# Experts block: deeper chunk pipeline (LEAD 4, five-slot rings) with the router steps of the next batch rescheduled

A Trainium2 kernel in raw Bass, reviewed for correctness before it was run.

## The reference

~~~python
import numpy as np
import jax
import jax.numpy as jnp
def _softmax(x, axis=-1):
    return jax.nn.softmax(x, axis=axis)
def _gelu(x):
    return jax.nn.gelu(x, approximate=True)
def _silu(x):
    return jax.nn.silu(x)
def _sigmoid(x):
    return jax.nn.sigmoid(x)
def _layernorm(x, axis=-1, eps=1e-05):
    m = jnp.mean(x, axis=axis, keepdims=True)
    v = jnp.var(x, axis=axis, keepdims=True)
    return (x - m) / jnp.sqrt(v + eps)
def _scatter_add(tgt, idx, src, axis=0):
    return tgt.at[idx].add(src)
def _segment_sum(src, seg, n):
    return jax.ops.segment_sum(src, seg, n)
kernel_name = 'mk_sandwich_d1_jaxref_r8_233588'
def setup_inputs(seed: int=0):
    np.random.seed(seed)
    _w = jnp.asarray
    def _L0_attn_setup():
        import jax, jax.numpy as jnp
        import numpy as np
        B, S, H = (2, 256, 128)
        NQ, NKV, HD, RANK = (16, 4, 64, 8)
        THETA = 10000.0
        LORA_SCALE = 16 / RANK
        ATTN_SCALE = 1.0 / np.sqrt(HD)
        def _lora_proj(x, W, A, Bm):
            return x @ W.T + x @ A.T @ Bm.T * LORA_SCALE
        def _rope(x, cos_h, sin_h):
            x1, x2 = (x[..., ::2], x[..., 1::2])
            return jnp.concatenate([x1 * cos_h - x2 * sin_h, x1 * sin_h + x2 * cos_h], axis=-1)
        def _forward(x, Wq, Wk, Wv, Wo, qA, qB, kA, kB, vA, vB, oA, oB):
            b, s, _ = x.shape
            q = _lora_proj(x, Wq, qA, qB).reshape(b, s, NQ, HD).transpose(0, 2, 1, 3)
            k = _lora_proj(x, Wk, kA, kB).reshape(b, s, NKV, HD).transpose(0, 2, 1, 3)
            v = _lora_proj(x, Wv, vA, vB).reshape(b, s, NKV, HD).transpose(0, 2, 1, 3)
            inv_freq = 1.0 / THETA ** (jnp.arange(0, HD, 2, dtype=jnp.float32) / HD)
            freqs = jnp.arange(s, dtype=jnp.float32)[:, None] * inv_freq[None, :]
            cos_h = jnp.cos(freqs)[None, None]
            sin_h = jnp.sin(freqs)[None, None]
            q = _rope(q, cos_h, sin_h)
            k = _rope(k, cos_h, sin_h)
            rep = NQ // NKV
            k = jnp.repeat(k, rep, axis=1)
            v = jnp.repeat(v, rep, axis=1)
            attn = jax.nn.softmax(jnp.einsum('bhqd,bhkd->bhqk', q, k) * ATTN_SCALE, axis=-1)
            out = jnp.einsum('bhqk,bhkd->bhqd', attn, v)
            out = out.transpose(0, 2, 1, 3).reshape(b, s, NQ * HD)
            return _lora_proj(out, Wo, oA, oB)
        key = jax.random.key(seed)
        ks = jax.random.split(key, 14)
        n = lambda k, shape, s: jax.random.normal(k, shape, jnp.float32) * s
        return {'x': n(ks[0], (B, S, H), 1.0), 'Wq': n(ks[1], (NQ * HD, H), 0.02), 'Wk': n(ks[2], (NKV * HD, H), 0.02), 'Wv': n(ks[3], (NKV * HD, H), 0.02), 'Wo': n(ks[4], (H, NQ * HD), 0.02), 'qA': n(ks[5], (RANK, H), 0.05), 'qB': n(ks[6], (NQ * HD, RANK), 0.05), 'kA': n(ks[7], (RANK, H), 0.05), 'kB': n(ks[8], (NKV * HD, RANK), 0.05), 'vA': n(ks[9], (RANK, H), 0.05), 'vB': n(ks[10], (NKV * HD, RANK), 0.05), 'oA': n(ks[11], (RANK, NQ * HD), 0.05), 'oB': n(ks[12], (H, RANK), 0.05)}
    _L0_attn_in = _L0_attn_setup()
    def _L0_ffn_setup():
        import jax, jax.numpy as jnp
        import numpy as np
        B, S, D = (4, 64, 128)
        E, K, H = (64, 8, 32)
        ES, HS = (2, 256)
        key = jax.random.key(seed)
        ks = jax.random.split(key, 8)
        scale = 0.02
        rn = lambda k, shape, s: jax.random.normal(k, shape, jnp.float32) * s
        return {'x': rn(ks[0], (B, S, D), 1.0), 'router_w': rn(ks[1], (D, E), scale), 'router_b': jnp.zeros((E,), jnp.float32), 'w1': rn(ks[2], (E, D, H), scale), 'b1': jnp.zeros((E, H), jnp.float32), 'w2': rn(ks[3], (E, H, D), scale), 'b2': jnp.zeros((E, D), jnp.float32), 'sw1': rn(ks[4], (ES, D, HS), scale), 'sb1': jnp.zeros((ES, HS), jnp.float32), 'sw2': rn(ks[5], (ES, HS, D), scale), 'sb2': jnp.zeros((ES, D), jnp.float32)}
    _L0_ffn_in = _L0_ffn_setup()
    _d = {'L0_attn_x': _L0_attn_in['x'], 'L0_attn_Wq': _L0_attn_in['Wq'], 'L0_attn_Wk': _L0_attn_in['Wk'], 'L0_attn_Wv': _L0_attn_in['Wv'], 'L0_attn_Wo': _L0_attn_in['Wo'], 'L0_attn_qA': _L0_attn_in['qA'], 'L0_attn_qB': _L0_attn_in['qB'], 'L0_attn_kA': _L0_attn_in['kA'], 'L0_attn_kB': _L0_attn_in['kB'], 'L0_attn_vA': _L0_attn_in['vA'], 'L0_attn_vB': _L0_attn_in['vB'], 'L0_attn_oA': _L0_attn_in['oA'], 'L0_attn_oB': _L0_attn_in['oB'], 'L0_ffn_router_w': _L0_ffn_in['router_w'], 'L0_ffn_router_b': _L0_ffn_in['router_b'], 'L0_ffn_w1': _L0_ffn_in['w1'], 'L0_ffn_b1': _L0_ffn_in['b1'], 'L0_ffn_w2': _L0_ffn_in['w2'], 'L0_ffn_b2': _L0_ffn_in['b2'], 'L0_ffn_sw1': _L0_ffn_in['sw1'], 'L0_ffn_sb1': _L0_ffn_in['sb1'], 'L0_ffn_sw2': _L0_ffn_in['sw2'], 'L0_ffn_sb2': _L0_ffn_in['sb2']}
    _x0 = _d['L0_attn_x']
    _d['L0_attn_x'] = jax.random.normal(jax.random.fold_in(jax.random.key(seed), 1), (16, 512, 128), dtype=_x0.dtype)
    del _x0
    return _d
def reference(L0_attn_x, L0_attn_Wq, L0_attn_Wk, L0_attn_Wv, L0_attn_Wo, L0_attn_qA, L0_attn_qB, L0_attn_kA, L0_attn_kB, L0_attn_vA, L0_attn_vB, L0_attn_oA, L0_attn_oB, L0_ffn_router_w, L0_ffn_router_b, L0_ffn_w1, L0_ffn_b1, L0_ffn_w2, L0_ffn_b2, L0_ffn_sw1, L0_ffn_sb1, L0_ffn_sw2, L0_ffn_sb2):
    def _L0_attn_ref(x, Wq, Wk, Wv, Wo, qA, qB, kA, kB, vA, vB, oA, oB):
        import jax, jax.numpy as jnp
        import numpy as np
        B, S, H = (2, 256, 128)
        NQ, NKV, HD, RANK = (16, 4, 64, 8)
        THETA = 10000.0
        LORA_SCALE = 16 / RANK
        ATTN_SCALE = 1.0 / np.sqrt(HD)
        def _lora_proj(x, W, A, Bm):
            return x @ W.T + x @ A.T @ Bm.T * LORA_SCALE
        def _rope(x, cos_h, sin_h):
            x1, x2 = (x[..., ::2], x[..., 1::2])
            return jnp.concatenate([x1 * cos_h - x2 * sin_h, x1 * sin_h + x2 * cos_h], axis=-1)
        def _forward(x, Wq, Wk, Wv, Wo, qA, qB, kA, kB, vA, vB, oA, oB):
            b, s, _ = x.shape
            q = _lora_proj(x, Wq, qA, qB).reshape(b, s, NQ, HD).transpose(0, 2, 1, 3)
            k = _lora_proj(x, Wk, kA, kB).reshape(b, s, NKV, HD).transpose(0, 2, 1, 3)
            v = _lora_proj(x, Wv, vA, vB).reshape(b, s, NKV, HD).transpose(0, 2, 1, 3)
            inv_freq = 1.0 / THETA ** (jnp.arange(0, HD, 2, dtype=jnp.float32) / HD)
            freqs = jnp.arange(s, dtype=jnp.float32)[:, None] * inv_freq[None, :]
            cos_h = jnp.cos(freqs)[None, None]
            sin_h = jnp.sin(freqs)[None, None]
            q = _rope(q, cos_h, sin_h)
            k = _rope(k, cos_h, sin_h)
            rep = NQ // NKV
            k = jnp.repeat(k, rep, axis=1)
            v = jnp.repeat(v, rep, axis=1)
            attn = jax.nn.softmax(jnp.einsum('bhqd,bhkd->bhqk', q, k) * ATTN_SCALE, axis=-1)
            out = jnp.einsum('bhqk,bhkd->bhqd', attn, v)
            out = out.transpose(0, 2, 1, 3).reshape(b, s, NQ * HD)
            return _lora_proj(out, Wo, oA, oB)
        return _forward(x, Wq, Wk, Wv, Wo, qA, qB, kA, kB, vA, vB, oA, oB)
    def _L0_ffn_ref(x, router_w, router_b, w1, b1, w2, b2, sw1, sb1, sw2, sb2):
        import jax, jax.numpy as jnp
        import numpy as np
        B, S, D = (4, 64, 128)
        E, K, H = (64, 8, 32)
        ES, HS = (2, 256)
        b_, s_, d_ = x.shape
        xf = x.reshape(-1, d_)
        probs = jax.nn.softmax(xf @ router_w + router_b, axis=-1)
        tw, ti = jax.lax.top_k(probs, K)
        tw = tw / jnp.sum(tw, axis=-1, keepdims=True)
        def body(acc, p):
            W1, B1, W2, B2, e = p
            h = jax.nn.silu(xf @ W1 + B1) @ W2 + B2
            cw = jnp.sum(jnp.where(ti == e, tw, 0.0), axis=-1)
            return (acc + cw[:, None] * h, None)
        routed, _ = jax.lax.scan(body, jnp.zeros_like(xf), (w1, b1, w2, b2, jnp.arange(w1.shape[0])))
        def shared_mlp(W1, B1, W2, B2):
            return jax.nn.silu(xf @ W1 + B1) @ W2 + B2
        shared = jnp.sum(jax.vmap(shared_mlp)(sw1, sb1, sw2, sb2), axis=0)
        return (routed + shared).reshape(b_, s_, d_)
    x = L0_attn_x
    x = x + _layernorm(_L0_attn_ref(_layernorm(x, axis=-1), L0_attn_Wq, L0_attn_Wk, L0_attn_Wv, L0_attn_Wo, L0_attn_qA, L0_attn_qB, L0_attn_kA, L0_attn_kB, L0_attn_vA, L0_attn_vB, L0_attn_oA, L0_attn_oB), axis=-1)
    x = x + _layernorm(_L0_ffn_ref(_layernorm(x, axis=-1), L0_ffn_router_w, L0_ffn_router_b, L0_ffn_w1, L0_ffn_b1, L0_ffn_w2, L0_ffn_b2, L0_ffn_sw1, L0_ffn_sb1, L0_ffn_sw2, L0_ffn_sb2), axis=-1)
    return x
_drawn_inputs = setup_inputs
def setup_inputs(seed=0):
    import zlib
    import numpy as np
    out = dict(_drawn_inputs(seed))
    spreads = {'L0_ffn_router_b': (0.0, 0.1),
     'L0_ffn_b1': (0.0, 0.8),
     'L0_ffn_b2': (0.0, 0.1),
     'L0_ffn_sb1': (0.0, 0.1),
     'L0_ffn_sb2': (0.0, 0.1)}
    factors = {'L0_ffn_w1': 3.416, 'L0_ffn_w2': 3.12}
    for name, (base, spread) in spreads.items():
        noise = np.random.default_rng([zlib.crc32(name.encode()), seed]).standard_normal(out[name].shape)
        drawn = base * np.exp(spread * noise) if base else spread * noise
        out[name] = jnp.asarray(drawn.astype(out[name].dtype))
    for name, factor in factors.items():
        out[name] = (out[name] * factor).astype(out[name].dtype)
    return out
~~~

## The kernel before

This version passed the check below.

Parts that the change does not touch are left out, as marked.

~~~python
from contextlib import ExitStack
import concourse.bass as bass
from concourse import mybir
F32 = mybir.dt.float32
F32R = mybir.dt.float32r
ALU = mybir.AluOpType
ACT = mybir.ActivationFunctionType
AX_X = mybir.AxisListType.X
P = 128
NQ, NKV, HD, RANK = 16, 4, 64, 8
HALF = HD // 2
NE, EH, TOPK = 64, 32, 8
ES, HS = 2, 256
EPS = 1e-5
LORA_SCALE = 16 / RANK
QK_SCALE = HD ** -0.5
class Batch:
    def __init__(self, const, reg=None):
        self.const, self.reg = const, reg
        self.parity = const % 2
    def plus(self, n):
        return Batch(self.const + n, self.reg)
# ... lines 23 to 29 left out
def attention_block(nc, ctx, args, x1_dram):
    x, Wq, Wk, Wv, Wo, qA, qB, kA, kB, vA, vB, oA, oB, cos_t, sin_t, ident_d, sel_d = args
    NB, S, D = x.shape
    TT = S // P
    UNITS = NQ * TT
    GROUPS = UNITS // 4
    PAIRS = NQ // 2
    QKV = (NQ + 2 * NKV) * HD
    OCH = QKV // P
    PROJ = TT * (QKV // 512)
    assert D == P and S == 512 and NB % 2 == 0 and NB >= 4
    def sb(name, shape, dt=F32):
        return ctx.enter_context(nc.sbuf_tensor(name, shape, dt))
    def psum(name):
        return ctx.enter_context(nc.psum_tensor(name, [P, 512], F32))
    def sem(name):
        return ctx.enter_context(nc.semaphore(name))
# ... lines 47 to 64 left out
    INV_ROWS = 32 + NQ
# ... lines 66 to 149 left out
    JOBS = len(jobs)
    job_of = {job: j for j, job in enumerate(jobs)}
    assert max(job_at) < UNITS - 4
    PREP_PE = 1 + JOBS
    ATTEND_AT = {1: (0,), 2: (1,), 3: (2, 3)}
    PREP_STATS, PREP_NORM, PREP_X = 1, 5, 7
    POST_INV, POST_SCALE = 2, 3
    POST_PROJ = POST_SCALE + PAIRS
    POST_Y = POST_PROJ + PAIRS
    POST_NORM = [POST_Y + 6 + 2 * t for t in range(TT)]
    POST_SUM = POST_NORM[-1] + 2
    PER_POST_PE = 1 + PAIRS + 1
# ... lines 162 to 176 left out
    def _(sp):
# ... lines 178 to 199 left out
        def load_x_again(a):
            if a.has(1, 0):
                sp.wait_ge(x1_done, a.nth(1, 0))
            sp.dma_start(x_again[:], x_tiles[:, bass.ds(a.index() * TT, TT), :]).then_inc(x_again_loaded, 16)
        def slot(b, left=0, first=False):
            if left >= 2:
                load_x(b.plus(2))
# ... lines 207 to 214 left out
    @block.gpsimd
    def _(pool):
        nc.gpsimd.memset(minus_half[:], -0.5)
        nc.gpsimd.memset(eps[:], EPS).then_inc(ready_pool, 1)
        pool.wait_ge(ready_pool, 1)
        def rstd_of(which, b, stat, done, chain_value):
            pool.wait_ge(stat, b.nth(1, 1))
            nc.gpsimd.tensor_tensor(rstd[:, which, :], mean_var[:, which, :, 1], eps[:], ALU.add).then_inc(pool_chain, 1)
            pool.wait_ge(pool_chain, chain_value)
            nc.gpsimd.tensor_tensor(rstd[:, which, :], rstd[:, which, :], minus_half[:], ALU.pow).then_inc(done, 1)
        def rotate(c, n):
            heads = 8 if tile_and_columns(n)[1] < 2 else NKV
            c4 = rope_c[n % 2][:, 0:heads * HD].rearrange("p (h e i) -> p h e i", e=2, i=HALF)
            s4 = rope_s[n % 2][:, 0:heads * HD].rearrange("p (h e i) -> p h e i", e=2, i=HALF)
            pool.wait_ge(roped, c.nth(PROJ, n + 1))
            nc.gpsimd.tensor_tensor(c4[:, :, 0, :], c4[:, :, 0, :], s4[:, :, 1, :], ALU.subtract)
            nc.gpsimd.tensor_tensor(c4[:, :, 1, :], c4[:, :, 1, :], s4[:, :, 0, :], ALU.add).then_inc(rope_sum, 1)
        def slot(b, left=0, first=False):
            if left:
                rstd_of(0, b.plus(1), prep_stat, prep_rstd, 2 if first else b.nth(2, 1))
# ... lines 235 to 244 left out
    @block.scalar
    def _(act):
        act.wait_ge(set_pe, 1)
        nc.scalar.activation(lora_b[:, 0:4, :], ps_scores[0][0:RANK, :], ACT.Copy, scale=LORA_SCALE)
        nc.scalar.activation(lora_b[:, 4:8, :], ps_scores[1][0:RANK, :], ACT.Copy, scale=LORA_SCALE)
        nc.scalar.activation(lora_b[:, 8:12, :], ps_scores[2][0:RANK, :], ACT.Copy, scale=LORA_SCALE)
        nc.scalar.activation(lora_b[:, 12, :], ps_turned[0][0:RANK, 0:P], ACT.Copy, scale=LORA_SCALE).then_inc(set_act, 1)
        act.wait_ge(set_pe, 2)
        for n in range(3):
            for c0, c1, is_v in ((0, 512, False),) if n < 2 else ((0, 256, False), (256, 512, True)):
# ... lines 255 to 259 left out
        ins.then_inc(set_act, 1)
        act.wait_ge(set_pe, 3)
        nc.scalar.activation(wo_t[:, 0:4, :], ps_turned[1][:].rearrange("p (c d) -> p c d", c=4), ACT.Copy)
        nc.scalar.activation(wo_t[:, 4:8, :], ps_out[:].rearrange("p (c d) -> p c d", c=4), ACT.Copy).then_inc(set_act, 1)
        def x_hi(c):
            act.wait_ge(prep_pe, c.nth(PREP_PE, 1))
            nc.scalar.activation(xt_hi[:], ps_prep[:], ACT.Copy).then_inc(xt_hi_done, 1)
        def stack_hi(c, j, n):
            tt, col = tile_and_columns(n)
            cols = slice(tt * P, tt * P + P)
            act.wait_ge(prep_pe, c.nth(PREP_PE, 1 + j + 1))
            for s in range(2):
                rows = slice(s * HD, s * HD + HD)
# ... lines 273 to 280 left out
        def exp(b, u):
            head, qt = unit(u)
            act.wait_ge(maxed, b.nth(UNITS, u + 1))
            if b.has(UNITS, u - 3):
                act.wait_ge(turned, b.nth(UNITS, u - 3))
            nc.scalar.activation(probs[:, u % 4, :], bank_of(u)[:], ACT.Exp,
                                 bias=neg_max[:, u % 4:u % 4 + 1],
                                 accum_out=sums[b.parity][:, qt, head:head + 1]).then_inc(exped, 1)
        def copy_turned(b, u):
            g = u // 4
            act.wait_ge(turned, b.nth(UNITS, u + 1))
            if u % 4 == 0 and b.has(GROUPS, g - 1):
                act.wait_ge(attended, b.nth(GROUPS, g - 1))
            qo = u % 4 // 2 * P
            nc.scalar.activation(probs_t[g % 2][:, u % 2, :, qo:qo + P],
                                 ps_turned[u % 2][:].rearrange("p (k q) -> p k q", k=4), ACT.Copy).then_inc(turned_out, 1)
        def copy_out(b, pair):
            act.wait_ge(attended, b.nth(GROUPS, 2 * pair + 2))
            if b.has(PAIRS, pair + 1 - PAIRS):
                act.wait_ge(projected, b.nth(PAIRS, pair + 1 - PAIRS))
            nc.scalar.activation(o_t[:, pair, :], ps_out[:], ACT.Copy).then_inc(o_copied, 1)
        def inverse_hi(a):
            act.wait_ge(post_pe, a.nth(PER_POST_PE, 1))
            nc.scalar.activation(inv_split[0:NQ, :], ps_post[0:NQ, :], ACT.Copy).then_inc(inv_hi_done, 1)
        def copy_y(a):
            act.wait_ge(projected, a.nth(PAIRS, PAIRS))
            nc.scalar.activation(y_t[:], ps_post[:], ACT.Copy).then_inc(y_copied, 1)
        def slot(b, left=0, first=False):
            for u in range(UNITS):
                if u % 8 == 4 and (u >= 12 or not first):
# ... lines 311 to 336 left out
    def _(dve):
# ... lines 338 to 368 left out
        def rope_products(c, j, n):
# ... lines 370 to 380 left out
            nc.vector.tensor_tensor(rope_s[r][:, 0:width].rearrange("p (h i) -> p h i", i=HALF), src, sn,
                                    ALU.mult).then_inc(roped, 1)
        def stack_lo(c, n):
            tt, col = tile_and_columns(n)
# ... lines 385 to 416 left out
        def scale_out(a, pair):
            dve.wait_ge(post_pe, a.nth(PER_POST_PE, 2 + pair))
            dve.wait_ge(o_copied, a.nth(PAIRS, pair + 1))
            nc.vector.tensor_tensor(o_t[:, pair, :], o_t[:, pair, :], ps_post[:], ALU.mult).then_inc(scaled, 1)
        def y_stats(a):
            dve.wait_ge(post_pe, a.nth(PER_POST_PE, PER_POST_PE))
# ... lines 423 to 429 left out
        def residual(a):
            dve.wait_ge(post_dve, a.nth(TT, TT))
            dve.wait_ge(x_again_loaded, a.nth(16, 16))
            nc.vector.tensor_tensor(x1[:], x1[:], x_again[:], ALU.add).then_inc(x1_done, 1)
        def slot(b, left=0, first=False):
            for u in range(UNITS):
                if u + 3 < UNITS:
# ... lines 437 to 480 left out
    def _(pe):
        mm, turn = nc.tensor.matmul, nc.tensor.transpose
        pe.wait_ge(const_loaded, 64)
        pe.wait_ge(w_loaded, 12 * 16)
# ... lines 485 to 488 left out
        for o in range(OCH):
            out = ps_scores[o // 4][:, o % 4 * P:(o % 4 + 1) * P]
            mm(out, w_raw[:, o, :], ident[:], start=True, stop=False)
            last = mm(out, lora_a[:, lora_of(o), :], lora_b[:, o, :], start=False, stop=True)
        last.then_inc(set_pe, 1)
        for o in range(PAIRS):
            out = (ps_turned[1], ps_out)[o // 4][:, o % 4 * P:(o % 4 + 1) * P]
            mm(out, wo_raw[:, o * P:(o + 1) * P], ident[:], start=True, stop=False)
            last = mm(out, oa_raw[:, o * P:(o + 1) * P], lora_b[:, OCH, :], start=False, stop=True)
        last.then_inc(set_pe, 1)
        pe.wait_ge(set_dve, 3)
# ... lines 500 to 516 left out
        def do_job(c, j, job):
# ... lines 518 to 520 left out
            if job[0] == "proj":
                rows, cols = slice(tt * P, tt * P + P), slice(col * 512, col * 512 + 512)
                mm(ps_prep[:], xt_hi[:, rows], wqkv_hi[:, cols], start=True, stop=False)
                mm(ps_prep[:], xt_hi[:, rows], wqkv_lo[:, cols], start=False, stop=False)
                mm(ps_prep[:], xt_lo[:, rows], wqkv_hi[:, cols], start=False, stop=True).then_inc(prep_pe, 1)
            else:
                pe.wait_ge(rope_sum, c.nth(PROJ, n + 1))
# ... lines 528 to 530 left out
        def scores(b, u, left=1):
# ... lines 532 to 541 left out
            q = q_stack[b.parity][:, head, qt * P:(qt + 1) * P]
            mm(out[:], q, k_stack[b.parity][:, head // 4, 0, :], start=True, stop=False)
            mm(out[:], q, k_stack[b.parity][:, head // 4, 1, :], start=False, stop=True).then_inc(scored, 1)
        def turn_probs(b, u):
            pe.wait_ge(exped, b.nth(UNITS, u + 1))
# ... lines 547 to 551 left out
        def attend(b, g, k):
            pair, half = g // 2, g % 2
            if k == 0:
                pe.wait_ge(turned_out, b.nth(UNITS, 4 * g + 4))
                if half == 0 and b.has(PAIRS, pair):
                    pe.wait_ge(o_copied, b.nth(PAIRS, pair))
            for j in range(2):
                kv = (2 * pair + j) // 4
                last = mm(ps_out[HD * j:HD * j + HD, half * 256:half * 256 + 256],
                          v_sb[b.parity][:, k, kv * HD:(kv + 1) * HD], probs_t[g % 2][:, j, k, :],
                          start=(k == 0), stop=(k == 3))
# ... lines 563 to 571 left out
        def spread_inverse(a, pair):
            if pair == 0:
                pe.wait_ge(inv_lo_done, a.nth(1, 1))
            else:
                pe.wait_ge(scaled, a.nth(PAIRS, pair))
            mm(ps_post[:], sel[:, pair * P:(pair + 1) * P], inv_split[:], start=True, stop=True).then_inc(post_pe, 1)
        def project(a, pair):
            pe.wait_ge(scaled, a.nth(PAIRS, PAIRS))
            mm(ps_post[:], wo_t[:, pair, :], o_t[:, pair, :], start=(pair == 0), stop=(pair == PAIRS - 1)).then_inc(projected, 1)
        def turn_y(a):
            pe.wait_ge(y_copied, a.nth(1, 1))
            for t in range(TT):
                last = turn(ps_post[:, t * P:(t + 1) * P], y_t[:, t * P:(t + 1) * P], ident[:])
            last.then_inc(post_pe, 1)
        def slot(b, left=0, first=False):
            for u in range(UNITS):
                turn_probs(b, u)
# ... lines 589 to 592 left out
                if u >= 4 or not first:
                    for k in ATTEND_AT.get(u % 4, ()):
                        attend(b if u >= 4 else b.plus(-1), (u // 4 - 1) % GROUPS, k)
                if left and u == PREP_X - 1:
                    turn_x(b.plus(1))
                if left and u in job_at:
                    do_job(b.plus(1), *job_at[u])
                if not first:
# ... lines 601 to 612 left out
            do_job(c, j, job)
        for u in range(3):
            scores(c, u)
        slots(pe, slot)
        a = Batch(NB - 1)
        for k in range(4):
            attend(a, GROUPS - 1, k)
        inverse_rows(a)
        for pair in range(PAIRS):
            spread_inverse(a, pair)
        for pair in range(PAIRS):
            project(a, pair)
        turn_y(a)
def experts_block(nc, ctx, args, x1_dram, out):
    router_w, router_b, w1, b1, w2, b2, sw1, sb1, sw2, sb2, ident_d = args
    NB, S, D = x1_dram.shape
    TT = S // P
    EC = NE * EH // P
    EPC = P // EH
    SC = ES * HS // P
    CHUNKS = EC + SC
    assert D == P and CHUNKS % 4 == 0
    def sb(name, shape, dt=F32):
        return ctx.enter_context(nc.sbuf_tensor(name, shape, dt))
    def psum(name):
        return ctx.enter_context(nc.psum_tensor(name, [P, 512], F32))
    def sem(name):
        return ctx.enter_context(nc.semaphore(name))
    w1_sb = sb("w1_sb", [P, CHUNKS * P])
    w1_hi = sb("w1_hi", [P, CHUNKS * P], F32R)
    w1_lo = sb("w1_lo", [P, CHUNKS * P], F32R)
    w2_sb = sb("w2_sb", [P, CHUNKS, D])
    w2_hi = sb("w2_hi", [P, CHUNKS, D], F32R)
    w2_lo = sb("w2_lo", [P, CHUNKS, D], F32R)
    bias_rows = sb("bias_rows", [CHUNKS + ES, P])
    bias_cols = sb("bias_cols", [P, CHUNKS + ES])
    sb2_sum = sb("sb2_sum", [P, 1])
    b2_sb = sb("b2_sb", [P, D])
    b2_hi = sb("b2_hi", [P, D], F32R)
    b2_lo = sb("b2_lo", [P, D], F32R)
    router_sb = sb("router_sb", [P, NE])
    router_bias = sb("router_bias", [P, NE])
    spread_raw = sb("spread_raw", [P, EC * P])
    spread = sb("spread", [P, EC * P], F32R)
    ident2 = sb("ident2", [P, P])
    xe_in = sb("xe_in", [P, TT, D])
    xe_norm = sb("xe_norm", [P, TT, D])
    xe_t = sb("xe_t", [P, S])
    xe_hi = [sb(f"xe_hi{i}", [P, S], F32R) for i in range(2)]
    xe_lo = [sb(f"xe_lo{i}", [P, S], F32R) for i in range(2)]
    weight_t = [sb(f"weight_t{i}", [P, S], F32R) for i in range(2)]
    hidden = sb("hidden", [P, 4, S])
    gated = sb("gated", [P, 4, S])
    gated_hi = sb("gated_hi", [P, 4, S], F32R)
    gated_lo = sb("gated_lo", [P, 4, S], F32R)
    logits = sb("logits", [P, TT, NE])
    expo = sb("expo", [P, TT, NE])
    chosen = sb("chosen", [P, TT, NE])
    weights = sb("weights", [P, TT, NE])
    weight_split = sb("weight_split", [P, TT, 2, NE])
    top8 = sb("top8", [P, TT, TOPK])
    small = sb("small", [P, 5, TT])
    ye_t = sb("ye_t", [P, S])
    xe_again = sb("xe_again", [P, TT, D])
    out_sb = sb("out_sb", [P, TT, D])
    stats = sb("stats2", [P, 2, TT, 6])
    mean_var = sb("mean_var2", [P, 2, TT, 2])
    rstd = sb("rstd2", [P, 2, TT])
    minus_half = sb("minus_half2", [P, TT])
    eps = sb("eps2", [P, TT])
    ps_hidden = [psum(f"ps_hidden{i}") for i in range(2)]
    ps_weight = [psum(f"ps_weight{i}") for i in range(3)]
    ps_y = [psum(f"ps_y{i}") for i in range(2)]
    ps_prep = psum("ps_prep2")
    loaded_small = sem("loaded_small")
    loaded_w1 = sem("loaded_w1")
# ... lines 689 to 697 left out
    pool_chain2 = sem("pool_chain2")
    prep_pe2 = sem("prep_pe2")
    xe_copied = sem("xe_copied")
    split_dve = sem("split_dve")
    route_dve = sem("route_dve")
    route_exp = sem("route_exp")
    weight_ready = sem("weight_ready")
    up_done = sem("up_done")
    activated = sem("activated")
    weighted = sem("weighted")
    gated_hi_done = sem("gated_hi_done")
    gated_lo_done = sem("gated_lo_done")
    down_done = sem("down_done")
    ye_copied = sem("ye_copied")
    post_pe2 = sem("post_pe2")
    post_stat2 = sem("post_stat2")
    post_rstd2 = sem("post_rstd2")
    post_dve2 = sem("post_dve2")
    xe_again_loaded = sem("xe_again_loaded")
    out_done = sem("out_done")
    out_stored = sem("out_stored")
    N_STATS, N_OUT, N_TURN, N_SPLIT, R_LOGITS, R_SHIFT, R_EXP = 0, 2, 3, 4, 4, 5, 6
    R_PROBS, R_TOP, R_MATCH, R_PICK, R_WEIGH, R_LO, R_TURN, R_COPY = 8, 9, 10, 11, 12, 13, 14, 14
    Y_TURN, Y_STATS, Y_NORM, Y_SUM = 1, 3, 16, 18
    LEAD = 3
    PREP_PE = 3
    ROUTE = 11
    x1_tiles = x1_dram.rearrange("b (t p) d -> p (b t) d", p=P)
    out_tiles = out.rearrange("b (t p) d -> p (b t) d", p=P)
    block = ctx.enter_context(nc.Block())
    def slots(eng, slot):
        slot(Batch(0), first=True, left=NB - 1)
        slot(Batch(1), left=NB - 2)
        if NB > 4:
            with eng.Fori(0, NB // 2 - 2) as i:
                slot(Batch(2, i), left=2)
                slot(Batch(3, i), left=2)
        slot(Batch(NB - 2), left=1)
        slot(Batch(NB - 1), left=0)
    @block.sync
    def _(sp):
        sp.dma_start(xe_in[:], x1_tiles[:, 0:TT, :]).then_inc(xe_loaded, 16)
        sp.dma_start(ident2[:], ident_d).then_inc(loaded_small, 16)
        sp.dma_start(router_sb[:], router_w).then_inc(loaded_small, 16)
        sp.dma_start(router_bias[:], router_b.partition_broadcast(P)).then_inc(loaded_small, 16)
        sp.dma_start(bias_rows[0:EC, :], b1.rearrange("(c e) h -> c (e h)", e=EPC)).then_inc(loaded_small, 16)
        sp.dma_start(bias_rows[EC:CHUNKS, :], sb1.rearrange("e (c h) -> (e c) h", h=P)).then_inc(loaded_small, 16)
        sp.dma_start(bias_rows[CHUNKS:CHUNKS + ES, :], sb2).then_inc(loaded_small, 16)
        sp.dma_start(b2_sb[0:NE, :], b2).then_inc(loaded_small, 16)
        sp.dma_start(b2_sb[NE:2 * NE, :], b2).then_inc(loaded_small, 16)
        sp.dma_start(w1_sb[:, 0:EC * P].rearrange("d (e h) -> d e h", e=NE), w1.rearrange("e d h -> d e h")).then_inc(loaded_w1, 16)
        sp.dma_start(w1_sb[:, EC * P:CHUNKS * P].rearrange("d (e h) -> d e h", e=ES), sw1.rearrange("e d h -> d e h")).then_inc(loaded_w1, 16)
        sp.dma_start(w2_sb[:, 0:EC, :], w2.rearrange("(c e) h d -> (e h) c d", e=EPC)).then_inc(loaded_w2, 16)
        sp.dma_start(w2_sb[:, EC:CHUNKS, :], sw2.rearrange("e (c h) d -> h (e c) d", h=P)).then_inc(loaded_w2, 16)
        def load_x1(c):
            sp.wait_ge(norm_dve, c.nth(1, 0))
# ... lines 754 to 758 left out
        def store(a):
            sp.wait_ge(out_done, a.nth(1, 1))
            sp.dma_start(out_tiles[:, bass.ds(a.index() * TT, TT), :], out_sb[:]).then_inc(out_stored, 16)
        def slot(b, left=0, first=False):
            if left >= 2:
                load_x1(b.plus(2))
# ... lines 765 to 769 left out
        load_again(Batch(NB - 1))
        store(Batch(NB - 1))
        sp.wait_ge(out_stored, 16 * NB)
    @block.gpsimd
    def _(pool):
        nc.gpsimd.memset(minus_half[:], -0.5)
        nc.gpsimd.memset(eps[:], EPS)
        nc.gpsimd.memset(spread_raw[:], 0.0).then_inc(set_pool, 1)
        pool.wait_ge(set_pool, 1)
        view = spread_raw[:].rearrange("p (c e h) -> p c e h", c=EC, e=EPC)
        for half in range(2):
            nc.gpsimd.affine_select(out=view, in_=view, compare_op=ALU.not_equal, fill=1.0, base=-half * NE,
                                    pattern=[[-EPC, EC], [-1, EPC], [0, EH]], channel_multiplier=1).then_inc(set_pool, 1)
            pool.wait_ge(set_pool, 2 + half)
        def rstd_of(which, b, stat, done, chain_value):
            pool.wait_ge(stat, b.nth(1, 1))
            nc.gpsimd.tensor_tensor(rstd[:, which, :], mean_var[:, which, :, 1], eps[:], ALU.add).then_inc(pool_chain2, 1)
            pool.wait_ge(pool_chain2, chain_value)
            nc.gpsimd.tensor_tensor(rstd[:, which, :], rstd[:, which, :], minus_half[:], ALU.pow).then_inc(done, 1)
        def gate_lo(b, c):
            pool.wait_ge(gated_hi_done, b.nth(CHUNKS, c + 1))
            if b.has(CHUNKS, c - 3):
                pool.wait_ge(down_done, b.nth(CHUNKS, c - 3))
            nc.gpsimd.tensor_tensor(gated_lo[:, c % 4, :], gated[:, c % 4, :], gated_hi[:, c % 4, :].bitcast(F32),
                                    ALU.subtract).then_inc(gated_lo_done, 1)
        def slot(b, left=0, first=False):
            for c in range(CHUNKS):
                if c + LEAD < CHUNKS:
                    gate_lo(b, c + LEAD)
                elif left:
                    gate_lo(b.plus(1), c + LEAD - CHUNKS)
                if left and c == N_STATS:
                    rstd_of(0, b.plus(1), norm_stat, norm_rstd, 2 if first else b.nth(2, 1))
                if not first and c == Y_STATS:
                    rstd_of(1, b.plus(-1), post_stat2, post_rstd2, b.nth(2, 2 if left else 1))
        rstd_of(0, Batch(0), norm_stat, norm_rstd, 1)
        for c in range(LEAD):
            gate_lo(Batch(0), c)
        slots(pool, slot)
        rstd_of(1, Batch(NB - 1), post_stat2, post_rstd2, 2 * NB)
    @block.scalar
    def _(act):
        act.wait_ge(set_pe2, 1)
        nc.scalar.activation(bias_cols[:], ps_y[0][:, 0:CHUNKS + ES], ACT.Copy).then_inc(set_act2, 1)
        act.wait_ge(set_act2, 1)
        act.wait_ge(set_dve2, 1)
        def copy_x(c):
            act.wait_ge(prep_pe2, c.nth(PREP_PE, 1))
            if c.has(2, 0):
                act.wait_ge(split_dve, c.nth(2, 0))
            nc.scalar.activation(xe_t[:], ps_prep[:], ACT.Copy).then_inc(xe_copied, 1)
        def activate(b, c):
            act.wait_ge(up_done, b.nth(CHUNKS, c + 1))
            if c < EC:
                if b.has(EC, max(c - 3, 0)):
                    act.wait_ge(weighted, b.nth(EC, max(c - 3, 0)))
                dst = hidden
            else:
                act.wait_ge(gated_lo_done, b.nth(CHUNKS, c - 3))
                dst = gated
            nc.scalar.activation(dst[:, c % 4, :], ps_hidden[c % 2][:], ACT.Silu, bias=bias_cols[:, c:c + 1]).then_inc(activated, 1)
        def exponentials(c):
            act.wait_ge(route_dve, c.nth(ROUTE, 3))
            nc.scalar.activation(expo[:], logits[:], ACT.Exp).then_inc(route_exp, 1)
        def copy_y(b):
            act.wait_ge(down_done, b.nth(CHUNKS, CHUNKS))
            if b.has(1, 0):
                act.wait_ge(post_pe2, b.nth(1, 0))
            nc.scalar.activation(ye_t[:], ps_y[b.parity][:], ACT.Identity, bias=sb2_sum[:, 0:1]).then_inc(ye_copied, 1)
        def slot(b, left=0, first=False):
            for c in range(CHUNKS):
                if not first and c == 0:
                    copy_y(b.plus(-1))
                if c + LEAD < CHUNKS:
                    activate(b, c + LEAD)
                elif left:
                    activate(b.plus(1), c + LEAD - CHUNKS)
                if left and c == N_TURN:
                    copy_x(b.plus(1))
                if left and c == R_EXP:
                    exponentials(b.plus(1))
        copy_x(Batch(0))
        exponentials(Batch(0))
        for c in range(LEAD):
            activate(Batch(0), c)
        slots(act, slot)
        copy_y(Batch(NB - 1))
    @block.vector
    def _(dve):
# ... lines 859 to 865 left out
        def normalise(which, out, src, t):
            return nc.vector.tensor_scalar(out[:, t, :], src[:, t, :], mean_var[:, which, t, 0:1], rstd[:, which, t:t + 1],
                                           ALU.subtract, ALU.mult)
        def norm_x(c):
            dve.wait_ge(xe_loaded, c.nth(16, 16))
# ... lines 871 to 887 left out
        def shift_logits(c):
            dve.wait_ge(prep_pe2, c.nth(PREP_PE, 2))
            bias = router_bias[:].unsqueeze(1).to_broadcast([P, TT, NE])
            nc.vector.tensor_tensor(logits[:], ps_prep[:, 0:TT * NE].rearrange("p (t e) -> p t e", t=TT), bias, ALU.add).then_inc(route_dve, 1)
            dve.wait_ge(route_dve, c.nth(ROUTE, 1))
            nc.vector.reduce_max(small[:, 0, :], logits[:], AX_X, negate=True).then_inc(route_dve, 1)
            dve.wait_ge(route_dve, c.nth(ROUTE, 2))
            nc.vector.tensor_tensor(logits[:], logits[:], per_token(0), ALU.add).then_inc(route_dve, 1)
        def probabilities(c):
# ... lines 897 to 900 left out
            dve.wait_ge(route_dve, c.nth(ROUTE, 5))
            nc.vector.tensor_tensor(expo[:], expo[:], per_token(2), ALU.mult).then_inc(route_dve, 1)
        def top(c):
            dve.drain()
            for t in range(TT):
                last = nc.vector.max(top8[:, t, :], expo[:, t, :])
            last.then_inc(route_dve, 1)
        def match(c):
# ... lines 909 to 913 left out
        def pick(c):
            dve.wait_ge(route_dve, c.nth(ROUTE, 8))
            nc.vector.scalar_tensor_tensor(weights[:], chosen[:], 0.0, expo[:], ALU.is_lt, ALU.mult)
            nc.vector.reciprocal(small[:, 4, :], small[:, 3, :]).then_inc(route_dve, 1)
        def weigh(c):
            dve.wait_ge(route_dve, c.nth(ROUTE, 9))
            nc.vector.tensor_tensor(weights[:], weights[:], per_token(4), ALU.mult).then_inc(route_dve, 1)
            dve.wait_ge(route_dve, c.nth(ROUTE, 10))
            if c.has(PREP_PE, 0):
                dve.wait_ge(prep_pe2, c.nth(PREP_PE, 0))
            nc.vector.tensor_copy(weight_split[:, :, 0, :].bitcast(F32R), weights[:]).then_inc(weight_ready, 1)
        def weigh_lo(c):
            dve.wait_ge(weight_ready, c.nth(2, 1))
            nc.vector.tensor_tensor(weight_split[:, :, 1, :], weights[:], weight_split[:, :, 0, :], ALU.subtract).then_inc(weight_ready, 1)
        def copy_weights(c):
            dve.wait_ge(prep_pe2, c.nth(PREP_PE, 3))
            if c.has(CHUNKS, -CHUNKS):
                dve.wait_ge(down_done, c.nth(CHUNKS, -CHUNKS))
            nc.vector.tensor_copy(weight_t[c.parity][:], ps_prep[:]).then_inc(route_dve, 1)
        def weigh_hidden(b, c):
            dve.wait_ge(activated, b.nth(CHUNKS, c + 1))
            if b.has(CHUNKS, c - 3):
                dve.wait_ge(gated_lo_done, b.nth(CHUNKS, c - 3))
            nc.vector.tensor_tensor(gated[:, c % 4, :], hidden[:, c % 4, :], ps_weight[c % 3][:], ALU.mult).then_inc(weighted, 1)
        def gate(b, c):
            if c < EC:
                weigh_hidden(b, c)
                dve.wait_ge(weighted, b.nth(EC, c + 1))
            else:
                dve.wait_ge(activated, b.nth(CHUNKS, c + 1))
            if b.has(CHUNKS, c - 3):
                dve.wait_ge(down_done, b.nth(CHUNKS, c - 3))
            nc.vector.tensor_copy(gated_hi[:, c % 4, :], gated[:, c % 4, :]).then_inc(gated_hi_done, 1)
        def y_stats(a):
            dve.wait_ge(post_pe2, a.nth(1, 1))
            variance(1, ps_y[a.parity][:].rearrange("p (t d) -> p t d", t=TT), post_stat2)
        def y_norm(a):
            dve.wait_ge(post_rstd2, a.nth(1, 1))
            if a.has(16, 0):
                dve.wait_ge(out_stored, a.nth(16, 0))
            for t in range(TT):
                last = normalise(1, out_sb, ps_y[a.parity][:].rearrange("p (t d) -> p t d", t=TT), t)
            last.then_inc(post_dve2, 1)
        def y_sum(a):
            dve.wait_ge(post_dve2, a.nth(1, 1))
            dve.wait_ge(xe_again_loaded, a.nth(16, 16))
            nc.vector.tensor_tensor(out_sb[:], out_sb[:], xe_again[:], ALU.add).then_inc(out_done, 1)
        ROUTER = {N_STATS: norm_x, N_OUT: norm_out, N_SPLIT: split_x, R_SHIFT: shift_logits, R_PROBS: probabilities,
                  R_TOP: top, R_MATCH: match, R_PICK: pick, R_WEIGH: weigh, R_LO: weigh_lo, R_COPY: copy_weights}
        def slot(b, left=0, first=False):
            for c in range(CHUNKS):
                if c + LEAD < CHUNKS:
                    gate(b, c + LEAD)
                elif left:
                    gate(b.plus(1), c + LEAD - CHUNKS)
                if left and c in ROUTER:
                    ROUTER[c](b.plus(1))
                if not first and c == Y_STATS:
                    y_stats(b.plus(-1))
                if not first and c == Y_NORM:
                    y_norm(b.plus(-1))
                if not first and c == Y_SUM:
                    y_sum(b.plus(-1))
        c = Batch(0)
# ... lines 978 to 980 left out
        dve.wait_ge(set_act2, 1)
        nc.vector.tensor_tensor(sb2_sum[:], bias_cols[:, CHUNKS:CHUNKS + 1], bias_cols[:, CHUNKS + 1:CHUNKS + 2], ALU.add).then_inc(set_dve2, 1)
        nc.vector.tensor_copy(b2_hi[:], b2_sb[:]).then_inc(set_dve2, 1)
        dve.wait_ge(set_dve2, 2)
# ... lines 985 to 999 left out
        dve.wait_ge(loaded_w2, 32)
        nc.vector.tensor_copy(w2_hi[:], w2_sb[:]).then_inc(set_dve2, 1)
        dve.wait_ge(set_dve2, 7)
        nc.vector.tensor_tensor(w2_lo[:], w2_sb[:], w2_hi[:].bitcast(F32), ALU.subtract).then_inc(set_dve2, 1)
        copy_weights(c)
        for k in range(LEAD):
            gate(c, k)
        slots(dve, slot)
# ... lines 1008 to 1011 left out
    def _(pe):
        mm, turn = nc.tensor.matmul, nc.tensor.transpose
        def turn_x(c):
            pe.wait_ge(norm_dve, c.nth(1, 1))
# ... lines 1016 to 1020 left out
        def make_logits(c):
            pe.wait_ge(xe_copied, c.nth(1, 1))
            for t in range(TT):
                last = mm(ps_prep[:, t * NE:(t + 1) * NE], xe_t[:, t * P:(t + 1) * P], router_sb[:], start=True, stop=True)
            last.then_inc(prep_pe2, 1)
        def turn_weights(c):
# ... lines 1027 to 1030 left out
        def up(b, c):
            if c == 0:
                pe.wait_ge(split_dve, b.nth(2, 2))
                pe.wait_ge(route_dve, b.nth(ROUTE, ROUTE))
            if b.has(CHUNKS, c - 1):
                pe.wait_ge(activated, b.nth(CHUNKS, c - 1))
            if c < EC:
                if b.has(EC, max(c - 2, 0)):
                    pe.wait_ge(weighted, b.nth(EC, max(c - 2, 0)))
                mm(ps_weight[c % 3][:], spread[:, c * P:(c + 1) * P], weight_t[b.parity][:], start=True, stop=True)
            cols = slice(c * P, (c + 1) * P)
            out = ps_hidden[c % 2][:]
            mm(out, w1_hi[:, cols], xe_hi[b.parity][:], start=True, stop=False)
            mm(out, w1_hi[:, cols], xe_lo[b.parity][:], start=False, stop=False)
            mm(out, w1_lo[:, cols], xe_hi[b.parity][:], start=False, stop=True).then_inc(up_done, 1)
        def down(b, c):
            out = ps_y[b.parity][:]
            if c == 0:
                if b.has(1, -1):
                    pe.wait_ge(post_dve2, b.nth(1, -1))
                mm(out, b2_hi[:], weight_t[b.parity][:], start=True, stop=False)
                mm(out, b2_lo[:], weight_t[b.parity][:], start=False, stop=False)
            pe.wait_ge(gated_hi_done, b.nth(CHUNKS, c + 1))
            mm(out, w2_hi[:, c, :], gated_hi[:, c % 4, :], start=False, stop=False)
            mm(out, w2_lo[:, c, :], gated_hi[:, c % 4, :], start=False, stop=False)
            pe.wait_ge(gated_lo_done, b.nth(CHUNKS, c + 1))
            mm(out, w2_hi[:, c, :], gated_lo[:, c % 4, :], start=False, stop=(c == CHUNKS - 1)).then_inc(down_done, 1)
        def turn_y(a):
            pe.wait_ge(ye_copied, a.nth(1, 1))
            for t in range(TT):
                last = turn(ps_y[a.parity][:, t * P:(t + 1) * P], ye_t[:, t * P:(t + 1) * P], ident2[:])
            last.then_inc(post_pe2, 1)
        def slot(b, left=0, first=False):
            for c in range(CHUNKS):
                down(b, c)
                if c + LEAD < CHUNKS:
                    up(b, c + LEAD)
                elif left:
                    up(b.plus(1), c + LEAD - CHUNKS)
                if left and c == N_TURN:
                    turn_x(b.plus(1))
                if left and c == R_LOGITS:
                    make_logits(b.plus(1))
                if left and c == R_TURN:
                    turn_weights(b.plus(1))
                if not first and c == Y_TURN:
                    turn_y(b.plus(-1))
        pe.wait_ge(loaded_small, 8 * 16)
# ... lines 1079 to 1083 left out
        pe.wait_ge(set_dve2, 6)
        for k in range(LEAD):
            up(c, k)
        pe.wait_ge(set_act2, 1)
# ... lines 1088 to 1090 left out
def layer_kernel(nc, x, Wq, Wk, Wv, Wo, qA, qB, kA, kB, vA, vB, oA, oB, router_w, router_b,
                 w1, b1, w2, b2, sw1, sb1, sw2, sb2, cos_t, sin_t, ident_d, sel_d, out):
    x1_dram = nc.dram_tensor("x_after_attention", x.shape, F32, kind="Internal").ap()
# ... lines 1094 to 1097 left out
_INS = ['L0_attn_x', 'L0_attn_Wq', 'L0_attn_Wk', 'L0_attn_Wv', 'L0_attn_Wo', 'L0_attn_qA', 'L0_attn_qB', 'L0_attn_kA',
# ... lines 1099 to 1110 left out
def kernel(**inputs):
# ... lines 1112 to 1114 left out
    from concourse.bass_utils import run_bass_kernel_spmd as _run
    nc = _bacc.Bacc("TRN2", target_bir_lowering=False, num_devices=1)
    arrays = {f"in_{name}_dram": _np.ascontiguousarray(inputs[name]) for name in _INS}
    shape = inputs['L0_attn_x'].shape
    arrays.update({f"const_{name}_dram": a for name, a in _constants(shape[1]).items()})
    args = [nc.dram_tensor(name, a.shape, _mybir.dt.from_np(a.dtype), kind="ExternalInput").ap()
            for name, a in arrays.items()]
    args.append(nc.dram_tensor("out_0_dram", shape, _mybir.dt.float32, kind="ExternalOutput").ap())
# ... lines 1123 to 1126 left out
~~~

## The change

The change lets the expert up-projections run four chunks ahead of the down-projections instead of three, so that activation, gating and the high/low split have more time to finish before the matmuls need them. The rings `hidden`, `gated`, `gated_hi` and `gated_lo` grow to `RING = LEAD + 1` slots, and every slot index and back-pressure wait is rewritten in terms of `RING`. The next batch's first `up` now comes one iteration earlier, so the router steps are packed closer together and its routing weights are ready by then.

~~~diff
--- before.py
+++ after.py
@@ -630,9 +630,11 @@
     EC = NE * EH // P
     EPC = P // EH
     SC = ES * HS // P
     CHUNKS = EC + SC
-    assert D == P and CHUNKS % 4 == 0
+    LEAD = 4
+    RING = LEAD + 1
+    assert D == P and CHUNKS % RING == 0
     def sb(name, shape, dt=F32):
         return ctx.enter_context(nc.sbuf_tensor(name, shape, dt))
     def psum(name):
         return ctx.enter_context(nc.psum_tensor(name, [P, 512], F32))
@@ -660,12 +662,12 @@
     xe_t = sb("xe_t", [P, S])
     xe_hi = [sb(f"xe_hi{i}", [P, S], F32R) for i in range(2)]
     xe_lo = [sb(f"xe_lo{i}", [P, S], F32R) for i in range(2)]
     weight_t = [sb(f"weight_t{i}", [P, S], F32R) for i in range(2)]
-    hidden = sb("hidden", [P, 4, S])
-    gated = sb("gated", [P, 4, S])
-    gated_hi = sb("gated_hi", [P, 4, S], F32R)
-    gated_lo = sb("gated_lo", [P, 4, S], F32R)
+    hidden = sb("hidden", [P, RING, S])
+    gated = sb("gated", [P, RING, S])
+    gated_hi = sb("gated_hi", [P, RING, S], F32R)
+    gated_lo = sb("gated_lo", [P, RING, S], F32R)
     logits = sb("logits", [P, TT, NE])
     expo = sb("expo", [P, TT, NE])
     chosen = sb("chosen", [P, TT, NE])
     weights = sb("weights", [P, TT, NE])
@@ -715,12 +717,11 @@
     post_dve2 = sem("post_dve2")
     xe_again_loaded = sem("xe_again_loaded")
     out_done = sem("out_done")
     out_stored = sem("out_stored")
-    N_STATS, N_OUT, N_TURN, N_SPLIT, R_LOGITS, R_SHIFT, R_EXP = 0, 2, 3, 4, 4, 5, 6
-    R_PROBS, R_TOP, R_MATCH, R_PICK, R_WEIGH, R_LO, R_TURN, R_COPY = 8, 9, 10, 11, 12, 13, 14, 14
+    N_STATS, N_OUT, N_TURN, N_SPLIT, R_LOGITS, R_SHIFT, R_EXP = 0, 2, 4, 5, 5, 6, 6
+    R_PROBS, R_TOP, R_MATCH, R_PICK, R_WEIGH, R_LO, R_TURN, R_COPY = 7, 8, 9, 10, 11, 11, 12, 13
     Y_TURN, Y_STATS, Y_NORM, Y_SUM = 1, 3, 16, 18
-    LEAD = 3
     PREP_PE = 3
     ROUTE = 11
     x1_tiles = x1_dram.rearrange("b (t p) d -> p (b t) d", p=P)
     out_tiles = out.rearrange("b (t p) d -> p (b t) d", p=P)
@@ -787,11 +788,11 @@
             pool.wait_ge(pool_chain2, chain_value)
             nc.gpsimd.tensor_tensor(rstd[:, which, :], rstd[:, which, :], minus_half[:], ALU.pow).then_inc(done, 1)
         def gate_lo(b, c):
             pool.wait_ge(gated_hi_done, b.nth(CHUNKS, c + 1))
-            if b.has(CHUNKS, c - 3):
-                pool.wait_ge(down_done, b.nth(CHUNKS, c - 3))
-            nc.gpsimd.tensor_tensor(gated_lo[:, c % 4, :], gated[:, c % 4, :], gated_hi[:, c % 4, :].bitcast(F32),
+            if b.has(CHUNKS, c + 1 - RING):
+                pool.wait_ge(down_done, b.nth(CHUNKS, c + 1 - RING))
+            nc.gpsimd.tensor_tensor(gated_lo[:, c % RING, :], gated[:, c % RING, :], gated_hi[:, c % RING, :].bitcast(F32),
                                     ALU.subtract).then_inc(gated_lo_done, 1)
         def slot(b, left=0, first=False):
             for c in range(CHUNKS):
                 if c + LEAD < CHUNKS:
@@ -820,15 +821,15 @@
             nc.scalar.activation(xe_t[:], ps_prep[:], ACT.Copy).then_inc(xe_copied, 1)
         def activate(b, c):
             act.wait_ge(up_done, b.nth(CHUNKS, c + 1))
             if c < EC:
-                if b.has(EC, max(c - 3, 0)):
-                    act.wait_ge(weighted, b.nth(EC, max(c - 3, 0)))
+                if b.has(EC, max(c + 1 - RING, 0)):
+                    act.wait_ge(weighted, b.nth(EC, max(c + 1 - RING, 0)))
                 dst = hidden
             else:
-                act.wait_ge(gated_lo_done, b.nth(CHUNKS, c - 3))
+                act.wait_ge(gated_lo_done, b.nth(CHUNKS, c + 1 - RING))
                 dst = gated
-            nc.scalar.activation(dst[:, c % 4, :], ps_hidden[c % 2][:], ACT.Silu, bias=bias_cols[:, c:c + 1]).then_inc(activated, 1)
+            nc.scalar.activation(dst[:, c % RING, :], ps_hidden[c % 2][:], ACT.Silu, bias=bias_cols[:, c:c + 1]).then_inc(activated, 1)
         def exponentials(c):
             act.wait_ge(route_dve, c.nth(ROUTE, 3))
             nc.scalar.activation(expo[:], logits[:], ACT.Exp).then_inc(route_exp, 1)
         def copy_y(b):
@@ -931,20 +932,20 @@
                 dve.wait_ge(down_done, c.nth(CHUNKS, -CHUNKS))
             nc.vector.tensor_copy(weight_t[c.parity][:], ps_prep[:]).then_inc(route_dve, 1)
         def weigh_hidden(b, c):
             dve.wait_ge(activated, b.nth(CHUNKS, c + 1))
-            if b.has(CHUNKS, c - 3):
-                dve.wait_ge(gated_lo_done, b.nth(CHUNKS, c - 3))
-            nc.vector.tensor_tensor(gated[:, c % 4, :], hidden[:, c % 4, :], ps_weight[c % 3][:], ALU.mult).then_inc(weighted, 1)
+            if b.has(CHUNKS, c + 1 - RING):
+                dve.wait_ge(gated_lo_done, b.nth(CHUNKS, c + 1 - RING))
+            nc.vector.tensor_tensor(gated[:, c % RING, :], hidden[:, c % RING, :], ps_weight[c % 3][:], ALU.mult).then_inc(weighted, 1)
         def gate(b, c):
             if c < EC:
                 weigh_hidden(b, c)
                 dve.wait_ge(weighted, b.nth(EC, c + 1))
             else:
                 dve.wait_ge(activated, b.nth(CHUNKS, c + 1))
-            if b.has(CHUNKS, c - 3):
-                dve.wait_ge(down_done, b.nth(CHUNKS, c - 3))
-            nc.vector.tensor_copy(gated_hi[:, c % 4, :], gated[:, c % 4, :]).then_inc(gated_hi_done, 1)
+            if b.has(CHUNKS, c + 1 - RING):
+                dve.wait_ge(down_done, b.nth(CHUNKS, c + 1 - RING))
+            nc.vector.tensor_copy(gated_hi[:, c % RING, :], gated[:, c % RING, :]).then_inc(gated_hi_done, 1)
         def y_stats(a):
             dve.wait_ge(post_pe2, a.nth(1, 1))
             variance(1, ps_y[a.parity][:].rearrange("p (t d) -> p t d", t=TT), post_stat2)
         def y_norm(a):
@@ -1050,12 +1051,12 @@
                     pe.wait_ge(post_dve2, b.nth(1, -1))
                 mm(out, b2_hi[:], weight_t[b.parity][:], start=True, stop=False)
                 mm(out, b2_lo[:], weight_t[b.parity][:], start=False, stop=False)
             pe.wait_ge(gated_hi_done, b.nth(CHUNKS, c + 1))
-            mm(out, w2_hi[:, c, :], gated_hi[:, c % 4, :], start=False, stop=False)
-            mm(out, w2_lo[:, c, :], gated_hi[:, c % 4, :], start=False, stop=False)
+            mm(out, w2_hi[:, c, :], gated_hi[:, c % RING, :], start=False, stop=False)
+            mm(out, w2_lo[:, c, :], gated_hi[:, c % RING, :], start=False, stop=False)
             pe.wait_ge(gated_lo_done, b.nth(CHUNKS, c + 1))
-            mm(out, w2_hi[:, c, :], gated_lo[:, c % 4, :], start=False, stop=(c == CHUNKS - 1)).then_inc(down_done, 1)
+            mm(out, w2_hi[:, c, :], gated_lo[:, c % RING, :], start=False, stop=(c == CHUNKS - 1)).then_inc(down_done, 1)
         def turn_y(a):
             pe.wait_ge(ye_copied, a.nth(1, 1))
             for t in range(TT):
                 last = turn(ps_y[a.parity][:, t * P:(t + 1) * P], ye_t[:, t * P:(t + 1) * P], ident2[:])
~~~

## The check

The check is the build for the chip, then a run in the instruction-level simulator with its race detector on. The run must end, and the outputs must be finite and agree with the reference within bounds. The ways it can end:

A. it passes
B. a data race: two accesses to the same memory (SBUF, PSUM or DRAM) that nothing orders, a PSUM bank conflict among them
C. a semaphore race: a wait that different increments can meet, or an increment or clear that is not ordered with a wait and can change what the wait sees
D. deadlock or hang: instructions wait on each other for ever, whether the build finds the cycle, the simulator stops, or the run times out
E. NaN or inf turns up in an output or on the way
F. wrong values: finite, but they differ from the reference by more than the check allows
G. a read of memory that was never written or still holds another tile's data, or an access out of bounds
H. the build refuses the kernel: no space, an operand or instruction that the hardware rules do not allow, or a check of the builder such as low-precision accumulation
I. the chip stops the program with an error

## The review, before the run

Numbers: EC = 16, SC = 4, CHUNKS = 20, LEAD = 4, RING = 5. The new assert holds because 20 % 5 == 0.

**Router schedule (least trusted).** The DVE dispatches router steps through a dict literal keyed by iteration number. The new keys are N_STATS 0, N_OUT 2, N_SPLIT 5, R_SHIFT 6, R_PROBS 7, R_TOP 8, R_MATCH 9, R_PICK 10, R_WEIGH 11, R_LO 11, R_COPY 13.
- Other shared numbers are harmless. R_LOGITS with N_SPLIT and R_EXP with R_SHIFT pair a DVE step with a PE or ACT step that is not in the dict.
- R_WEIGH and R_LO are both DVE steps and both dict keys. In `R_WEIGH: weigh, R_LO: weigh_lo` the later entry replaces the earlier one, so `ROUTER[11]` is `weigh_lo` and no slot calls `weigh`. The old values 12 and 13 were distinct.

Counts: `weight_ready` rises by two per batch, once at the end of `weigh` and once in `weigh_lo`. After batch 0's setup it is 2. In the first slot, iteration 11, the DVE runs `weigh_lo(Batch(1))`, whose first line is `dve.wait_ge(weight_ready, c.nth(2, 1))`, that is 3. Only the dropped `weigh` could supply the third increment, and the DVE itself is now blocked. If the hidden setup lines walked the dict instead, batch 0 would stop in the same way at 1.

The rest then stalls:
- The DVE has issued `gate(b, 15)` and never reaches `gate(b, 16)`.
- Pool waits for chunk 16's `gated_hi_done`.
- PE's `turn_weights` at iteration 12 needs the split weights.
- `up(Batch(1), 0)` would need `route_dve` at 22, which also lacks `weigh`'s increment.

This is the unsatisfiable semaphore wait that the Trainium skill's "Debugging Trainium Hangs" page lists as a hang cause.

**Could something fail earlier?**
- `gated_hi`/`gated_lo`: chunk c overwrites chunk c-5's slot. The waits on `down_done` at `c + 1 - RING` = c-4 mean that chunk c-5 has been consumed. Safe.
- `gated`: the DVE write, and ACT's write for c >= 16, wait on `gated_lo_done` at c-4. That covers Pool's read of chunk c-5 and, through `gated_hi_done`, the DVE's read. For c = 16 this is chunk 11, and both use slot 1. Safe.
- `hidden`: 16 is not a multiple of 5, so batches do not line up by slot count. `max(c + 1 - RING, 0)` makes chunks 0 to 4 wait for all 16 of the previous batch. Safe.
- `ps_hidden[c % 2]` is guarded by `activated` at c-1, and `ps_weight[c % 3]` by `weighted` at c-2. Neither depends on LEAD. Safe.
- Chunk pipeline cycle: PE issues `up(c+3)` before `down(c)`. It needs chunk c+1 activated and chunk c weighed, and the gate of chunk c needs only `down(c-5)`. No cycle.
- Router steps before iteration 11: PE turns x at 4, ACT copies it at 4 and PE makes logits at 5. The DVE shifts at 6; ACT's exponentials at 6 follow `activate(10)`, which is what the DVE's `gate(10)` needs. `probabilities` follows at 7. No cycle.
- `ps_prep`: ACT's copy precedes the logits matmul through `xe_copied`, and the DVE's shift precedes later use. Safe.
- Space: the four rings take 40 KiB per partition, 8 KiB more than before. The block totals roughly 150 KiB against about 208 KiB usable. PSUM stays at 2 + 3 + 2 + 1 = 8 banks.
- Arithmetic, dtypes and accumulation flags are unchanged.

Every access before the stall is ordered as in the passing version, and the stall comes before any wrong value could be stored.

Chances: A 2%, B 1%, C 1%, D 93%, E 0.5%, F 1%, G 0.5%, H 1%, I 0%.

Forecast: D.

## The result

The version deadlocked.

~~~text
DeadlockException: Deadlock detected!
simulate(): machine quiescent with 41 timeline(s) still parked — deadlock:
  core 0 I-11870: parked on SemWait { wait: SyncWait { sync_type: semaphore, id: 146, ant_name: Some("norm_dve"), wait_mode: sem_ge_imm, wait_value: Some(3), wait_reg: None }, receive_overhead_ns: 0 }
  core 0 I-12008: parked on SemWait { wait: SyncWait { sync_type: semaphore, id: 159, ant_name: Some("gated_hi_done"), wait_mode: sem_ge_imm, wait_value: Some(17), wait_reg: None }, receive_overhead_ns: 8 }
  core 0 I-12540: parked on SemWait { wait: SyncWait { sync_type: semaphore, id: 156, ant_name: Some("up_done"), wait_mode: sem_ge_imm, wait_value: Some(18), wait_reg: None }, receive_overhead_ns: 4 }
  core 0 I-13256: parked on SemWait { wait: SyncWait { sync_type: semaphore, id: 155, ant_name: Some("weight_ready"), wait_mode: sem_ge_imm, wait_value: Some(3), wait_reg: None }, receive_overhead_ns: 7 }
  core 0 I-13258: parked on DeviceAcquire { device: Engine { engine: DVE, component: WAIT_STAGE }, role: OTHER, parts: DeviceParts { mask: 65535, mode: 0 } }
  core 0 I-14557: parked on DeviceAcquire { device: Engine { engine: PE, component: WAIT_STAGE }, role: OTHER, parts: DeviceParts { mask: 65535, mode: 0 } }
  core 0 I-14557: parked on SemWait { wait: SyncWait { sync_type: semaphore, id: 155, ant_name: Some("weight_ready"), wait_mode: sem_ge_imm, wait_value: Some(4), wait_reg: None }, receive_overhead_ns: 29 }
  core 0 I-14558: parked on DeviceAcquire { device: Engine { engine: PE, component: WAIT_STAGE }, role: OTHER, parts: DeviceParts { mask: 65535, mode: 0 } }
  core 0 I-14559: parked on DeviceAcquire { device: Engine { engine: PE, component: WAIT_STAGE }, role: OTHER, parts: DeviceParts { mask: 65535, mode: 0 } }
  core 0 I-14560: parked on DeviceAcquire { device: Engine { engine: PE, component: WAIT_STAGE }, role: OTHER, parts: DeviceParts { mask: 65535, mode: 0 } }
  core 0 I-14562: parked on DeviceAcquire { device: Engine { engine: PE, component: WAIT_STAGE }, role: OTHER, parts: DeviceParts { mask: 65535, mode: 0 } }
  core 0 I-14563: parked on DeviceAcquire { device: Engine { engine: PE, component: WAIT_STAGE }, role: OTHER, parts: DeviceParts { mask: 65535, mode: 0 } }
  core 0 I-14565: parked on DeviceAcquire { device: Engine { engine: PE, component: WAIT_STAGE }, role: OTHER, parts: DeviceParts { mask: 65535, mode: 0 } }
  core 0 I-14567: parked on DeviceAcquire { device: Engine { engine: PE, component: WAIT_STAGE }, role: OTHER, parts: DeviceParts { mask: 65535, mode: 0 } }
[cut]
~~~

## The repair

A later version passed the same check. Against the failing version:

~~~diff
--- before.py
+++ after.py
@@ -953,28 +953,29 @@
             if a.has(16, 0):
                 dve.wait_ge(out_stored, a.nth(16, 0))
             for t in range(TT):
                 last = normalise(1, out_sb, ps_y[a.parity][:].rearrange("p (t d) -> p t d", t=TT), t)
             last.then_inc(post_dve2, 1)
         def y_sum(a):
             dve.wait_ge(post_dve2, a.nth(1, 1))
             dve.wait_ge(xe_again_loaded, a.nth(16, 16))
             nc.vector.tensor_tensor(out_sb[:], out_sb[:], xe_again[:], ALU.add).then_inc(out_done, 1)
-        ROUTER = {N_STATS: norm_x, N_OUT: norm_out, N_SPLIT: split_x, R_SHIFT: shift_logits, R_PROBS: probabilities,
-                  R_TOP: top, R_MATCH: match, R_PICK: pick, R_WEIGH: weigh, R_LO: weigh_lo, R_COPY: copy_weights}
+        ROUTER = [(N_STATS, norm_x), (N_OUT, norm_out), (N_SPLIT, split_x), (R_SHIFT, shift_logits), (R_PROBS, probabilities),
+                  (R_TOP, top), (R_MATCH, match), (R_PICK, pick), (R_WEIGH, weigh), (R_LO, weigh_lo), (R_COPY, copy_weights)]
         def slot(b, left=0, first=False):
             for c in range(CHUNKS):
                 if c + LEAD < CHUNKS:
                     gate(b, c + LEAD)
                 elif left:
                     gate(b.plus(1), c + LEAD - CHUNKS)
-                if left and c in ROUTER:
-                    ROUTER[c](b.plus(1))
+                for step, stage in ROUTER:
+                    if left and c == step:
+                        stage(b.plus(1))
                 if not first and c == Y_STATS:
                     y_stats(b.plus(-1))
                 if not first and c == Y_NORM:
                     y_norm(b.plus(-1))
                 if not first and c == Y_SUM:
                     y_sum(b.plus(-1))
         c = Batch(0)
         dve.wait_ge(loaded_small, 8 * 16)
         norm_x(c)
~~~

## Which parts matter

Each of these was run through the same check:

- only the part of the repair at lines 962 to 963 (from `ROUTER = {N_STATS: norm_x, N_OUT: norm_out, N_SPLIT: split_x, R_SHIFT:`) of the failing version: deadlocked, as before

## Why

**The fault.** The change sets `R_WEIGH` and `R_LO` both to 11. Both are keys of one dict literal, `R_WEIGH: weigh, R_LO: weigh_lo`. Python keeps only the last value for a repeated key and raises nothing. `ROUTER[11]` is therefore `weigh_lo`, and no slot ever emits `weigh`. The old values, 12 and 13, were distinct.

**The arithmetic.** In the printed lines `weight_ready` has two increments per batch: one from the last instruction of `weigh`, one from `weigh_lo`. The body of `nth` is left out, but every printed value fits count per batch times batch index, plus n. Batch 0 is prepared before the slots and brings the semaphore to 2.

In the first slot the DVE reaches c = 11. It runs `gate(b, 15)` and then `weigh_lo(Batch(1))`, whose first line is `dve.wait_ge(weight_ready, c.nth(2, 1))`, a wait for 3. In code order the supplier, `weigh(Batch(1))`, should stand before this wait on the same engine, and it is absent. This is a wait whose increment was never emitted; no cycle of waiters is needed.

**The printed lines of the message** (it is cut) fit that stop.
- `weight_ready` at 3 is I-13256. The only printed wait for that value is the one in `weigh_lo(Batch(1))`, and I-13258 is parked at the DVE's wait stage.
- `weight_ready` at 4 is a PE instruction. At c = 12 the PE issues `down(b, 12)`, then `up(b, 16)`, then `turn_weights(Batch(1))`. The body of that last function is left out, but it must read both halves of the split, and 4 is the count after both.
- `gated_hi_done` at 17 fits Pool's `gate_lo(b, 16)`. The DVE would supply it with `gate(b, 16)` at c = 12, after the step where it is stuck.
- `up_done` at 18 fits ACT's `activate(b, 17)`. The PE would supply it with `up(b, 17)` at c = 13, after `turn_weights`.
- `norm_dve` at 3 fits SP's `load_x1(Batch(3))` in the second slot. It needs batch 2's normalisation, which the DVE runs in its own second slot.

**The repair.** `ROUTER` becomes a list of pairs, so both entries with step 11 survive. The loop `for step, stage in ROUTER:` with `if left and c == step:` calls every match in list order. `weigh` comes first and brings the count to 3; `weigh_lo` then passes and brings it to 4. The wait in `weigh` for `c.nth(ROUTE, 9)` is met by `pick`, issued at c = 10. The missing instructions are restored, so this is a cure, and no wait was weakened.

**Which parts count.** The list alone, lines 962 to 963, deadlocked. By reading, the reason is `c in ROUTER`: an integer is never equal to a tuple, so the test is always false and the DVE emits no router step inside the slots. Others must then stall, for example Pool at c = 0 in `rstd_of(0, b.plus(1), ...)`. The message of that run is not shown, so where it stopped is not settled. The new loop alone would try to unpack integer dict keys and should raise in Python (not run). The repair has no other lines, so its two halves work only together.

Giving `R_LO` a free number such as 12 should also remove the collision (not run).

The repaired version keeps `LEAD = 4`, `RING = 5` and all the new step numbers. The rings and rewritten waits therefore did not cause the deadlock.

## On a chip

Yes: the Vector engine would wait for ever on a third `weight_ready` increment that only `weigh_lo` instructions, held at or behind that same wait, could still make, the other engines would stall behind it, and the execute would time out. This rests on the code and on the Trainium skill's "Debugging Trainium Hangs", which lists unsatisfiable semaphore waits among the causes of kernel hangs; no chip run is shown.

## The review in hindsight

The review was right in cause and letter. The deciding step was to write out the new step numbers and ask which of them are keys of the same dict: "R_WEIGH and R_LO are both DVE steps and both dict keys." It separated this pair from the shared numbers that do no harm, such as `R_LOGITS` with `N_SPLIT`, where only one of the two is in the dict.

It then counted `weight_ready` to 2 after batch 0 and named the wait for 3 in the first slot at iteration 11. The tool reports that value. It also predicted Pool stuck on chunk 16's `gated_hi_done`, reported as 17, and the PE stuck in `turn_weights`, reported as `weight_ready` at 4.

It left open whether the hidden setup walks the dict, in which case batch 0 would stop at 1. The reported 3 settles that batch 0's setup called both steps. The ring checks it closed as safe agree with the repaired version, which passed with those rings unchanged. No real flaw appears in the chain that led to the forecast.

## What to carry to other kernels

When a schedule is repacked, list every step number again and look for equal ones among the steps that one engine dispatches. If the dispatch table is a dict keyed by step, two equal numbers silently delete a stage together with its semaphore increments. If the table changes from a dict to a list of pairs, change the membership test and the lookup with it: here the list alone still deadlocked.
